# A change to a kernel

A Trainium2 kernel in Tile for eight cores. Each change is traced through the code before it is run; then its result is given, and at the end why.

## The inputs

From the reference program:

~~~python
kernel_name = 'mk_flamingo_gated_d1_seqx_r8_65349a'
~~~

The reference program's inputs, by name, type and shape, before any split over the cores:

~~~text
x: bfloat16 [32, 128, 128]
ctx_1024: bfloat16 [32, 128, 128]
mask_BxS2_ff0: bfloat16 [32, 128]
g_xattn: bfloat16 [1]
g_ffn: bfloat16 [1]
L0_xattn_wq: bfloat16 [128, 128]
L0_xattn_bq: bfloat16 [128]
L0_xattn_wk: bfloat16 [128, 128]
L0_xattn_bk: bfloat16 [128]
L0_xattn_wv: bfloat16 [128, 128]
L0_xattn_bv: bfloat16 [128]
L0_xattn_wo: bfloat16 [128, 128]
L0_xattn_bo: bfloat16 [128]
L0_ffn_gate_w: bfloat16 [128, 8]
L0_ffn_w1: bfloat16 [8, 128, 512]
L0_ffn_w3: bfloat16 [8, 128, 512]
L0_ffn_w2: bfloat16 [8, 512, 128]
~~~

## The kernel

This version passes the check below.

~~~python
import numpy as np
import ml_dtypes
import concourse.bass as bass
from concourse import mybir
from concourse.libnrt import PhysicalAddress, get_dma_mask_from_physical, logical_to_physical_core_id
AX = ("core_a", "core_b", "hbm")
BF = mybir.dt.bfloat16
F32 = mybir.dt.float32
U32 = mybir.dt.uint32
ALU = mybir.AluOpType
ACT = mybir.ActivationFunctionType
NB, S, D, H, DK, E, F = 4, 128, 128, 16, 8, 8, 512
NC = F // 128
def input_shard_spec():
    return {"x": (AX, None, None), "ctx_1024": (AX, None, None), "mask_BxS2_ff0": (AX, None)}
def send_mask(src, dst):
    full = get_dma_mask_from_physical(src, dst)
    engines = [i for i in range(16) if full >> i & 1]
    if len(engines) > 8:
        engines = engines[::2]
    return sum(1 << i for i in engines)
def constants():
    i = np.arange(128)
    window = (np.abs(i[:, None] - i[None, :]) <= 32) | (i[:, None] < 16) | (i[None, :] < 16)
    keep = window.astype(np.float32)
    cb = np.concatenate([np.eye(128), keep], 1).astype(ml_dtypes.bfloat16)
    hm = ((i[:, None] // 8) % 4 == np.arange(4)[None, :]).astype(np.float32)
    io = np.tile(np.arange(8, dtype=np.float32), (128, 1))
    cf = np.concatenate([np.eye(128, dtype=np.float32), hm, io], 1).astype(np.float32)
    return cb, cf
def kernel(tc, ins, outs):
    nc = tc.nc
    out = outs[0]
    ov = out.rearrange("(r b) t d -> b t r d", b=NB)
    cb_np, cf_np = constants()
    cb_d, cf_d = nc.inline_tensor(cb_np, name="const_bf"), nc.inline_tensor(cf_np, name="const_f32")
    V, A, P, T, SP = nc.vector, nc.scalar, nc.gpsimd, nc.tensor, nc.sync
    with (
        tc.sbuf_pool(name="const", bufs=1) as cst,
        tc.sbuf_pool(name="work", bufs=3) as wk,
        tc.psum_pool(name="big", bufs=5) as pbig,
        tc.psum_pool(name="misc", bufs=3) as pmisc,
    ):
        def sb(shape, dt, name):
            return cst.tile(shape, dt, name=name)
        X = [sb([128, 2, D], BF, f"X{h}") for h in range(2)]
        C = sb([128, NB, D], BF, "C")
        CB, CF = sb([128, 256], BF, "CB"), sb([128, 140], F32, "CF")
        WQ, WK, WV, WO = (sb([128, 128], BF, n) for n in ("WQ", "WK", "WV", "WO"))
        GW, MK = sb([128, 8], BF, "GW"), sb([128, NB], BF, "MK")
        BQ, BK, BV = (sb([128, 1], BF, n) for n in ("BQ", "BK", "BV"))
        BO, GG = sb([1, 128], BF, "BO"), sb([128, 2], BF, "GG")
        W1, W3 = sb([128, E, F], BF, "W1"), sb([128, E, F], BF, "W3")
        W2 = sb([128, E, NC, D], BF, "W2")
        xv = ins["x"].rearrange("b t d -> t b d")
        SP.dma_start(out=X[0][:], in_=xv[:, 0:2])
        A.dma_start(out=C[:], in_=ins["ctx_1024"].rearrange("b t d -> t b d"))
        SP.dma_start(out=CB[:], in_=cb_d[:])
        A.dma_start(out=WK[:], in_=ins["L0_xattn_wk"][:])
        P.dma_start(out=BK[:], in_=ins["L0_xattn_bk"][:].unsqueeze(1))
        SP.dma_start(out=X[1][:], in_=xv[:, 2:4])
        A.dma_start(out=WV[:], in_=ins["L0_xattn_wv"][:])
        SP.dma_start(out=WQ[:], in_=ins["L0_xattn_wq"][:])
        P.dma_start(out=MK[:], in_=ins["mask_BxS2_ff0"].rearrange("b s -> s b"))
        SP.dma_start(out=BQ[:], in_=ins["L0_xattn_bq"][:].unsqueeze(1))
        SP.dma_start(out=CF[:], in_=cf_d[:])
        P.dma_start(out=GG[:, 0:1], in_=ins["g_xattn"][:].unsqueeze(0).broadcast_to([128, 1]))
        P.dma_start(out=GG[:, 1:2], in_=ins["g_ffn"][:].unsqueeze(0).broadcast_to([128, 1]))
        SP.dma_start(out=WO[:], in_=ins["L0_xattn_wo"][:])
        SP.dma_start(out=BV[:], in_=ins["L0_xattn_bv"][:].unsqueeze(1))
        SP.dma_start(out=BO[:], in_=ins["L0_xattn_bo"][:].unsqueeze(0))
        SP.dma_start(out=GW[:], in_=ins["L0_ffn_gate_w"][:])
        for lo, hi in ((0, 2), (2, 8)):
            SP.dma_start(out=W1[:, lo:hi], in_=ins["L0_ffn_w1"][lo:hi].rearrange("e d f -> d e f"))
            SP.dma_start(out=W3[:, lo:hi], in_=ins["L0_ffn_w3"][lo:hi].rearrange("e d f -> d e f"))
            SP.dma_start(out=W2[:, lo:hi], in_=ins["L0_ffn_w2"][lo:hi].rearrange("e (p c) d -> p e c d", c=NC))
        IDB, WM = CB[:, 0:128], CB[:, 128:256]
        IDF, HM, IOT = CF[:, 0:128], CF[:, 128:132], CF[:, 132:140]
        HALF, ONES, warm = sb([128, 2], F32, "HALF"), sb([1, 128], BF, "ONES"), sb([128, 2], F32, "warm")
        V.memset(HALF[:], -0.5)
        V.memset(ONES[:], 1.0)
        A.activation(warm[:], HALF[:], ACT.Exp)
        CT, XT = sb([128, NB, 128], BF, "CT"), sb([128, NB, 128], BF, "XT")
        KT, QT = sb([128, NB, 128], BF, "KT"), sb([128, NB, 128], BF, "QT")
        QX, VX = sb([128, NB, 4, 128], BF, "QX"), sb([128, NB, H, DK + 1], BF, "VX")
        XN = sb([128, NB, D], BF, "XN")
        st, mv, rs = sb([128, NB, 6], F32, "st"), sb([128, NB, 2], F32, "mv"), sb([128, NB], F32, "rs")
        TG, EM, TGH = sb([128, 2], F32, "TG"), sb([128, NB], F32, "EM"), sb([128, 1], F32, "TGH")
        def rstd(dst, var):
            P.tensor_scalar(dst, var, 1e-5, None, ALU.add)
            P.tensor_tensor(dst, dst, HALF[:, 0:dst.shape[1]], ALU.pow)
        for h in range(2):
            for b in (2 * h, 2 * h + 1):
                V.bn_stats(st[:, b], X[h][:, b - 2 * h])
                V.bn_aggr(mv[:, b], st[:, b])
            rstd(rs[:, 2 * h:2 * h + 2], mv[:, 2 * h:2 * h + 2, 1])
        ct_ps = pmisc.tile([128, NB, 128], BF, name="ct_ps", tag="m")
        for b in range(NB):
            T.transpose(ct_ps[:, b], C[:, b], IDB)
        A.copy(CT[:], ct_ps[:])
        k_ps = pbig.tile([128, NB, 128], F32, name="k_ps", tag="b")
        T.matmul(k_ps[:], WK[:], CT[:], start=True, stop=True)
        A.activation(KT[:], k_ps[:], ACT.Identity, bias=BK[:])
        for h in range(2):
            hb = slice(2 * h, 2 * h + 2)
            xt_ps = pmisc.tile([128, 2, 128], BF, name="xt_ps", tag="m")
            for b in (2 * h, 2 * h + 1):
                V.tensor_scalar(XN[:, b], X[h][:, b - 2 * h], mv[:, b, 0:1], rs[:, b:b + 1], ALU.subtract, ALU.mult)
                T.transpose(xt_ps[:, b - 2 * h], XN[:, b], IDB)
            V.tensor_copy(XT[:, hb], xt_ps[:])
            q_ps = pbig.tile([128, 2, 128], F32, name="q_ps", tag="b")
            T.matmul(q_ps[:], WQ[:], XT[:, hb], start=True, stop=True)
            A.activation(QT[:, hb], q_ps[:], ACT.Identity, bias=BQ[:])
            for v in range(4):
                V.tensor_scalar(QX[:, hb, v], QT[:, hb], HM[:, v:v + 1], None, ALU.mult)
        A.activation(EM[:], MK[:], ACT.Exp)
        v_ps = pbig.tile([128, NB, 128], F32, name="v_ps", tag="b")
        for b in range(NB):
            T.matmul(v_ps[:, b], CT[:, b], WV[:], start=True, stop=True)
        for b in range(NB):
            V.tensor_scalar(VX[:, b, :, 0:DK], v_ps[:, b].rearrange("p (h k) -> p h k", h=H), EM[:, b:b + 1], None, ALU.mult)
        P.tensor_copy(VX[:, :, :, DK], EM[:].unsqueeze(2).broadcast_to([128, NB, H]))
        X1, BVB = sb([128, NB, D], F32, "XRES"), sb([128, 128], BF, "BVB")
        BR, WOF, GWF = sb([128, 128], F32, "BR"), sb([128, 128], F32, "WOF"), sb([128, 8], F32, "GWF")
        def residual():
            A.activation(TG[:], GG[:], ACT.Tanh)
            P.tensor_scalar(TGH[:], TG[:, 1:2], 0.5, None, ALU.mult)
            P.tensor_copy(BVB[:], BV[:].broadcast_to([128, 128]))
            P.tensor_copy(WOF[:], WO[:])
            P.tensor_copy(GWF[:], GW[:])
            b_ps = pmisc.tile([128, 128], F32, name="b_ps", tag="m")
            T.matmul(b_ps[:], BVB[:], WO[:], start=True, stop=False)
            T.matmul(b_ps[:], ONES[:], BO[:], start=False, stop=True)
            V.tensor_scalar(BR[:], b_ps[:], TG[:, 0:1], None, ALU.mult)
            for h in range(2):
                P.tensor_tensor(X1[:, 2 * h:2 * h + 2], X[h][:], BR[:].unsqueeze(1).broadcast_to([128, 2, 128]), ALU.add)
        RD = sb([128, NB, H], F32, "RD")
        ACC, ACC2 = sb([128, NB, D], F32, "ACC"), sb([128, NB, D], F32, "ACC2")
        NT, GWT = sb([128, NB, 128], BF, "NT"), sb([128, NB, E], F32, "GWT")
        PT = {}
        last_exp = None
        def scores(b):
            nonlocal last_exp
            PT[b] = wk.tile([128, 4, 4, 128], BF, name="PT")
            for g in range(4):
                s_ps = pbig.tile([128, 4, 128], F32, name="s_ps", tag="b")
                rows = slice(32 * g, 32 * g + 32)
                T.matmul(s_ps[:], KT[rows, b], QX[rows, b], start=True, stop=True)
                last_exp = A.activation(PT[b][:, g], s_ps[:], ACT.Exp, scale=float(1.0 / np.sqrt(DK)))
                V.tensor_tensor(PT[b][:, g], PT[b][:, g], WM.unsqueeze(1).broadcast_to([128, 4, 128]), ALU.mult)
        def attend(b):
            fp = pmisc.tile([128, 512], F32, name="fp", tag="m")
            o_ps = fp[:, 0:144].rearrange("p (h k) -> p h k", h=H)
            ot_ps, w_ps, n_ps, l_ps = fp[:, 144:272], fp[:, 272:400], fp[:, 0:128], fp[:, 400:408]
            for h in range(H):
                T.matmul(o_ps[:, h], PT[b][:, h // 4, h % 4], VX[:, b, h], start=True, stop=True)
            V.reciprocal(RD[:, b], o_ps[:, :, DK])
            O = wk.tile([128, H, DK], F32, name="O")
            V.tensor_tensor(O[:], o_ps[:, :, 0:DK], RD[:, b].unsqueeze(2).broadcast_to([128, H, DK]), ALU.mult)
            T.transpose(ot_ps, O[:].rearrange("p h k -> p (h k)"), IDF)
            OT = wk.tile([128, 128], F32, name="OT")
            V.tensor_copy(OT[:], ot_ps)
            T.matmul(w_ps, OT[:], WOF[:], start=True, stop=True)
            V.scalar_tensor_tensor(ACC[:, b], w_ps, TG[:, 0:1], X1[:, b], ALU.mult, ALU.add)
            st2, mv2, rs2 = (wk.tile([128, n], F32, name=f"ln{n}") for n in (6, 2, 1))
            V.bn_stats(st2[:], ACC[:, b])
            V.bn_aggr(mv2[:], st2[:])
            rstd(rs2[:], mv2[:, 1:2])
            N2 = wk.tile([128, 128], F32, name="N2")
            V.tensor_scalar(N2[:], ACC[:, b], mv2[:, 0:1], rs2[:], ALU.subtract, ALU.mult)
            T.transpose(n_ps, N2[:], IDF)
            V.tensor_copy(NT[:, b], n_ps)
            NTF = wk.tile([128, 128], F32, name="NTF")
            V.tensor_copy(NTF[:], n_ps)
            T.matmul(l_ps, NTF[:], GWF[:], start=True, stop=True)
            lg, top = wk.tile([128, 8], F32, name="lg"), wk.tile([128, 8], F32, name="top")
            idx, idf = wk.tile([128, 8], U32, name="idx"), wk.tile([128, 2], F32, name="idf")
            V.tensor_copy(lg[:], l_ps)
            V.max(top[:], lg[:])
            V.max_index(idx[:], top[:], lg[:])
            P.tensor_copy(idf[:], idx[:, 0:2])
            dl, th, ww = (wk.tile([128, n], F32, name=nm) for n, nm in ((1, "dl"), (1, "th"), (2, "ww")))
            P.tensor_tensor(dl[:], top[:, 0:1], top[:, 1:2], ALU.subtract)
            A.activation(th[:], dl[:], ACT.Tanh, scale=0.5)
            P.tensor_scalar(ww[:, 0:1], th[:], 1.0, TGH[:], ALU.add, ALU.mult)
            P.tensor_tensor(ww[:, 1:2], TG[:, 1:2], ww[:, 0:1], ALU.subtract)
            g0, g1 = wk.tile([128, 8], F32, name="g0"), wk.tile([128, 8], F32, name="g1")
            P.tensor_scalar(g0[:], IOT, idf[:, 0:1], ww[:, 0:1], ALU.is_equal, ALU.mult)
            P.tensor_scalar(g1[:], IOT, idf[:, 1:2], ww[:, 1:2], ALU.is_equal, ALU.mult)
            P.tensor_tensor(GWT[:, b], g0[:], g1[:], ALU.add)
        scores(0)
        residual()
        scores(1)
        attend(0)
        scores(2)
        attend(1)
        scores(3)
        attend(2)
        attend(3)
        G = [sb([128, 8, D], BF, f"G{b}") for b in range(NB)]
        for b in range(NB):
            P.memset(G[b][:], 0.0)
        R = cst.tile([128, NB, D], BF, name="R")
        with tc.collective(replica_groups=[list(range(8))], shared_outs=[g[:] for g in G], sems=NB) as cc:
            for b in range(NB):
                for e in range(E):
                    h1 = pbig.tile([128, NC, 128], F32, name="h1", tag="b")
                    h3 = pbig.tile([128, NC, 128], F32, name="h3", tag="b")
                    w1v = W1[:, e].rearrange("d (p c) -> d c p", c=NC)
                    w3v = W3[:, e].rearrange("d (p c) -> d c p", c=NC)
                    for c in range(NC):
                        T.matmul(h1[:, c], w1v[:, c], NT[:, b], start=True, stop=True)
                    for c in range(NC):
                        T.matmul(h3[:, c], w3v[:, c], NT[:, b], start=True, stop=True)
                    sl = wk.tile([128, NC, 128], BF, name="sl")
                    with tc.issue_after(last_exp.ins):
                        A.activation(sl[:], h1[:], ACT.Silu)
                    hh = wk.tile([128, NC, 128], BF, name="hh")
                    V.tensor_tensor(hh[:], h3[:], sl[:], ALU.mult)
                    y = pmisc.tile([128, 128], F32, name="y", tag="m")
                    for c in range(NC):
                        T.matmul(y[:], hh[:, c], W2[:, e, c], start=(c == 0), stop=(c == NC - 1))
                    if e % 2 == 0:
                        V.scalar_tensor_tensor(ACC[:, b], y[:], GWT[:, b, e:e + 1], ACC[:, b], ALU.mult, ALU.add)
                    else:
                        ya = wk.tile([128, 128], F32, name="ya")
                        dst = ACC2[:, b] if e == 1 else ya[:]
                        A.activation(dst, y[:], ACT.Copy, scale=GWT[:, b, e:e + 1])
                        if e > 1:
                            P.tensor_tensor(ACC2[:, b], ACC2[:, b], ya[:], ALU.add)
                V.tensor_tensor(R[:, b], ACC[:, b], ACC2[:, b], ALU.add)
                for arm in tc.SwitchCoreId([mybir.EngineType.Pool]):
                    rank = arm.logical % 8
                    if rank == 0:
                        cc.wait_entry_barrier(synchronizes=[G[b][:]])
                        P.tensor_copy(G[b][:, 0, :], R[:, b])
                        cc.wait_inc(cc.sems[b], 7 * 8, acquire=[G[b][:]])
                    else:
                        root = logical_to_physical_core_id(arm.logical - rank, arm.node_id_4, trn_type="TRN2")
                        pa = PhysicalAddress.from_phys(root, node_id=arm.node_id_4)
                        cc.remote_dma(G[b][:, rank, :], R[:, b], remote_sem=cc.sems[b], pid=pa.pnc,
                                      routing_id=pa.rid, dma_engine_mask=send_mask(arm.pa.phys, root))
                SP.dma_start(out=ov[b], in_=G[b][:])
~~~

## The check

Each version is built for the chip and then run in the instruction-level simulator with its race detector on. The run must end, and the outputs must be finite and agree with the reference within bounds. A version can fail by a data race, a semaphore race, a deadlock, NaN or inf, wrong values, a read of memory that it has not written, or a refusal by the build. The simulator fills memory that was never written with NaN and refuses most reads of bytes that still belong to an earlier tile. Tile gives a tile its slot at its first write; tiles of one tag take their slots in the order in which the code first writes them, while other ready work may be reordered; a deadlock over slots is found when the kernel is built.

## Change 1, to the kernel above

~~~diff
--- before.py
+++ after.py
@@ -22,12 +22,40 @@
 def constants():
     i = np.arange(128)
     window = (np.abs(i[:, None] - i[None, :]) <= 32) | (i[:, None] < 16) | (i[None, :] < 16)
-    keep = window.astype(np.float32)
-    cb = np.concatenate([np.eye(128), keep], 1).astype(ml_dtypes.bfloat16)
+    neg = np.where(window, 0.0, -1e30)
+    cb = np.concatenate([np.eye(128), neg], 1).astype(ml_dtypes.bfloat16)
     hm = ((i[:, None] // 8) % 4 == np.arange(4)[None, :]).astype(np.float32)
     io = np.tile(np.arange(8, dtype=np.float32), (128, 1))
     cf = np.concatenate([np.eye(128, dtype=np.float32), hm, io], 1).astype(np.float32)
     return cb, cf
+class Plan:
+    def __init__(self, slots, hop=0.18):
+        self.ops, self.slots, self.hop = [], slots, hop
+    def op(self, key, eng, us, deps, fn, acq=(), rel=()):
+        self.ops.append((key, eng, us, tuple(deps), fn, tuple(acq), tuple(rel)))
+    def run(self, start):
+        end, free, left = dict(start), {}, list(self.ops)
+        pools = {t: [0.0] * n for t, n in self.slots.items()}
+        while left:
+            best = None
+            for i, (key, eng, us, deps, fn, acq, rel) in enumerate(left):
+                if any(d not in end for d in deps):
+                    continue
+                if any(len(pools[t]) < acq.count(t) for t in acq):
+                    continue
+                t0 = max([free.get(eng, 0.0)] + [end[d] + self.hop for d in deps]
+                         + [sorted(pools[t])[acq.count(t) - 1] + self.hop for t in acq])
+                if best is None or t0 < best[0] - 1e-9:
+                    best = (t0, i)
+            t0, i = best
+            key, eng, us, deps, fn, acq, rel = left.pop(i)
+            for t in acq:
+                pools[t].remove(min(pools[t]))
+            end[key] = free[eng] = t0 + us
+            for t in rel:
+                pools[t].append(end[key])
+            fn()
+        return end
 def kernel(tc, ins, outs):
     nc = tc.nc
     out = outs[0]
@@ -74,170 +102,219 @@
             SP.dma_start(out=W1[:, lo:hi], in_=ins["L0_ffn_w1"][lo:hi].rearrange("e d f -> d e f"))
             SP.dma_start(out=W3[:, lo:hi], in_=ins["L0_ffn_w3"][lo:hi].rearrange("e d f -> d e f"))
             SP.dma_start(out=W2[:, lo:hi], in_=ins["L0_ffn_w2"][lo:hi].rearrange("e (p c) d -> p e c d", c=NC))
-        IDB, WM = CB[:, 0:128], CB[:, 128:256]
+        IDB, NEG = CB[:, 0:128], CB[:, 128:256]
         IDF, HM, IOT = CF[:, 0:128], CF[:, 128:132], CF[:, 132:140]
+        G = [sb([128, 8, D], BF, f"G{b}") for b in range(NB)]
         HALF, ONES, warm = sb([128, 2], F32, "HALF"), sb([1, 128], BF, "ONES"), sb([128, 2], F32, "warm")
         V.memset(HALF[:], -0.5)
         V.memset(ONES[:], 1.0)
         A.activation(warm[:], HALF[:], ACT.Exp)
+        for b in range(NB):
+            V.memset(G[b][:], 0.0)
         CT, XT = sb([128, NB, 128], BF, "CT"), sb([128, NB, 128], BF, "XT")
         KT, QT = sb([128, NB, 128], BF, "KT"), sb([128, NB, 128], BF, "QT")
         QX, VX = sb([128, NB, 4, 128], BF, "QX"), sb([128, NB, H, DK + 1], BF, "VX")
         XN = sb([128, NB, D], BF, "XN")
         st, mv, rs = sb([128, NB, 6], F32, "st"), sb([128, NB, 2], F32, "mv"), sb([128, NB], F32, "rs")
         TG, EM, TGH = sb([128, 2], F32, "TG"), sb([128, NB], F32, "EM"), sb([128, 1], F32, "TGH")
+        X1, BVB = sb([128, NB, D], F32, "XRES"), sb([128, 128], BF, "BVB")
+        BR, WOF, GWF = sb([128, 128], F32, "BR"), sb([128, 128], F32, "WOF"), sb([128, 8], F32, "GWF")
+        RD = sb([128, NB, H], F32, "RD")
+        ACC, ACC2 = sb([128, NB, D], F32, "ACC"), sb([128, NB, D], F32, "ACC2")
+        NT, GWT = sb([128, NB, 128], BF, "NT"), sb([128, NB, E], F32, "GWT")
+        PT = [sb([128, 4, 4, 128], BF, f"PT{b}") for b in range(NB)]
+        R = sb([128, NB, D], BF, "R")
+        SCALE = float(1.0 / np.sqrt(DK))
+        t = {}
+        plan = Plan({"b": 5, "m": 3})
+        op = plan.op
         def rstd(dst, var):
             P.tensor_scalar(dst, var, 1e-5, None, ALU.add)
             P.tensor_tensor(dst, dst, HALF[:, 0:dst.shape[1]], ALU.pow)
-        for h in range(2):
+        def psum(key, pool, tag, shape, dt=F32):
+            t[key] = pool.tile(shape, dt, name=key.rstrip("0123456789_"), tag=tag)
+            return t[key]
+        def bn(h):
             for b in (2 * h, 2 * h + 1):
                 V.bn_stats(st[:, b], X[h][:, b - 2 * h])
+            for b in (2 * h, 2 * h + 1):
                 V.bn_aggr(mv[:, b], st[:, b])
-            rstd(rs[:, 2 * h:2 * h + 2], mv[:, 2 * h:2 * h + 2, 1])
-        ct_ps = pmisc.tile([128, NB, 128], BF, name="ct_ps", tag="m")
-        for b in range(NB):
-            T.transpose(ct_ps[:, b], C[:, b], IDB)
-        A.copy(CT[:], ct_ps[:])
-        k_ps = pbig.tile([128, NB, 128], F32, name="k_ps", tag="b")
-        T.matmul(k_ps[:], WK[:], CT[:], start=True, stop=True)
-        A.activation(KT[:], k_ps[:], ACT.Identity, bias=BK[:])
+        def xn(h):
+            for b in (2 * h, 2 * h + 1):
+                V.tensor_scalar(XN[:, b], X[h][:, b - 2 * h], mv[:, b, 0:1], rs[:, b:b + 1], ALU.subtract, ALU.mult)
+        def xt(h):
+            p = psum(f"xt{h}", pmisc, "m", [128, 2, 128], BF)
+            for b in (2 * h, 2 * h + 1):
+                T.transpose(p[:, b - 2 * h], XN[:, b], IDB)
+        def qx(h):
+            hb = slice(2 * h, 2 * h + 2)
+            for v in range(4):
+                V.tensor_scalar(QX[:, hb, v], QT[:, hb], HM[:, v:v + 1], None, ALU.mult)
+        def ct():
+            p = psum("ct", pmisc, "m", [128, NB, 128], BF)
+            for b in range(NB):
+                T.transpose(p[:, b], C[:, b], IDB)
+        def vmm():
+            p = psum("v", pbig, "b", [128, NB, 128])
+            for b in range(NB):
+                T.matmul(p[:, b], CT[:, b], WV[:], start=True, stop=True)
+        def vx():
+            for b in range(NB):
+                V.tensor_scalar(VX[:, b, :, 0:DK], t["v"][:, b].rearrange("p (h k) -> p h k", h=H), EM[:, b:b + 1], None, ALU.mult)
+        def brow():
+            p = psum("br", pmisc, "m", [128, 128])
+            T.matmul(p[:], BVB[:], WO[:], start=True, stop=False)
+            T.matmul(p[:], ONES[:], BO[:], start=False, stop=True)
+        op("bn0", "V", 0.6, ["x0"], lambda: bn(0))
+        op("rs0", "P", 0.6, ["bn0"], lambda: rstd(rs[:, 0:2], mv[:, 0:2, 1]))
+        op("ct", "T", 0.5, ["c"], ct, ["m"])
+        op("CT", "A", 0.5, ["ct"], lambda: A.copy(CT[:], t["ct"][:]), (), ["m"])
+        op("k", "T", 0.45, ["CT"], lambda: T.matmul(psum("k", pbig, "b", [128, NB, 128])[:], WK[:], CT[:], start=True, stop=True), ["b"])
+        op("KT", "A", 0.55, ["k"], lambda: A.activation(KT[:], t["k"][:], ACT.Identity, bias=BK[:]), (), ["b"])
+        op("bn1", "V", 0.6, ["x1"], lambda: bn(1))
+        op("xn0", "V", 0.45, ["rs0"], lambda: xn(0))
+        op("rs1", "P", 0.6, ["bn1"], lambda: rstd(rs[:, 2:4], mv[:, 2:4, 1]))
+        op("EM", "A", 0.1, ["KT"], lambda: A.activation(EM[:], MK[:], ACT.Exp))
+        op("TG", "A", 0.1, ["EM"], lambda: A.activation(TG[:], GG[:], ACT.Tanh))
         for h in range(2):
             hb = slice(2 * h, 2 * h + 2)
-            xt_ps = pmisc.tile([128, 2, 128], BF, name="xt_ps", tag="m")
-            for b in (2 * h, 2 * h + 1):
-                V.tensor_scalar(XN[:, b], X[h][:, b - 2 * h], mv[:, b, 0:1], rs[:, b:b + 1], ALU.subtract, ALU.mult)
-                T.transpose(xt_ps[:, b - 2 * h], XN[:, b], IDB)
-            V.tensor_copy(XT[:, hb], xt_ps[:])
-            q_ps = pbig.tile([128, 2, 128], F32, name="q_ps", tag="b")
-            T.matmul(q_ps[:], WQ[:], XT[:, hb], start=True, stop=True)
-            A.activation(QT[:, hb], q_ps[:], ACT.Identity, bias=BQ[:])
-            for v in range(4):
-                V.tensor_scalar(QX[:, hb, v], QT[:, hb], HM[:, v:v + 1], None, ALU.mult)
-        A.activation(EM[:], MK[:], ACT.Exp)
-        v_ps = pbig.tile([128, NB, 128], F32, name="v_ps", tag="b")
-        for b in range(NB):
-            T.matmul(v_ps[:, b], CT[:, b], WV[:], start=True, stop=True)
-        for b in range(NB):
-            V.tensor_scalar(VX[:, b, :, 0:DK], v_ps[:, b].rearrange("p (h k) -> p h k", h=H), EM[:, b:b + 1], None, ALU.mult)
-        P.tensor_copy(VX[:, :, :, DK], EM[:].unsqueeze(2).broadcast_to([128, NB, H]))
-        X1, BVB = sb([128, NB, D], F32, "XRES"), sb([128, 128], BF, "BVB")
-        BR, WOF, GWF = sb([128, 128], F32, "BR"), sb([128, 128], F32, "WOF"), sb([128, 8], F32, "GWF")
-        def residual():
-            A.activation(TG[:], GG[:], ACT.Tanh)
-            P.tensor_scalar(TGH[:], TG[:, 1:2], 0.5, None, ALU.mult)
-            P.tensor_copy(BVB[:], BV[:].broadcast_to([128, 128]))
-            P.tensor_copy(WOF[:], WO[:])
-            P.tensor_copy(GWF[:], GW[:])
-            b_ps = pmisc.tile([128, 128], F32, name="b_ps", tag="m")
-            T.matmul(b_ps[:], BVB[:], WO[:], start=True, stop=False)
-            T.matmul(b_ps[:], ONES[:], BO[:], start=False, stop=True)
-            V.tensor_scalar(BR[:], b_ps[:], TG[:, 0:1], None, ALU.mult)
-            for h in range(2):
-                P.tensor_tensor(X1[:, 2 * h:2 * h + 2], X[h][:], BR[:].unsqueeze(1).broadcast_to([128, 2, 128]), ALU.add)
-        RD = sb([128, NB, H], F32, "RD")
-        ACC, ACC2 = sb([128, NB, D], F32, "ACC"), sb([128, NB, D], F32, "ACC2")
-        NT, GWT = sb([128, NB, 128], BF, "NT"), sb([128, NB, E], F32, "GWT")
-        PT = {}
-        last_exp = None
+            if h == 1:
+                op("xn1", "V", 0.45, ["rs1"], lambda: xn(1))
+            op(f"xt{h}", "T", 0.25, [f"xn{h}"], lambda h=h: xt(h), ["m"])
+            op(f"XT{h}", "V", 0.2, [f"xt{h}"], lambda h=h, hb=hb: V.tensor_copy(XT[:, hb], t[f"xt{h}"][:]), (), ["m"])
+            op(f"q{h}", "T", 0.3, [f"XT{h}"], lambda h=h, hb=hb: T.matmul(psum(f"q{h}", pbig, "b", [128, 2, 128])[:], WQ[:], XT[:, hb], start=True, stop=True), ["b"])
+            op(f"QT{h}", "A", 0.36, [f"q{h}", "KT"], lambda h=h, hb=hb: A.activation(QT[:, hb], t[f"q{h}"][:], ACT.Identity, bias=BQ[:]), (), ["b"])
+            op(f"qx{h}", "V", 0.8, [f"QT{h}"], lambda h=h: qx(h))
+        def smask(b, g):
+            T.matmul(psum(f"s{b}_{g}", pbig, "b", [128, 4, 128])[:], IDB, NEG.unsqueeze(1).broadcast_to([128, 4, 128]), start=True, stop=False)
         def scores(b):
-            nonlocal last_exp
-            PT[b] = wk.tile([128, 4, 4, 128], BF, name="PT")
             for g in range(4):
-                s_ps = pbig.tile([128, 4, 128], F32, name="s_ps", tag="b")
                 rows = slice(32 * g, 32 * g + 32)
-                T.matmul(s_ps[:], KT[rows, b], QX[rows, b], start=True, stop=True)
-                last_exp = A.activation(PT[b][:, g], s_ps[:], ACT.Exp, scale=float(1.0 / np.sqrt(DK)))
-                V.tensor_tensor(PT[b][:, g], PT[b][:, g], WM.unsqueeze(1).broadcast_to([128, 4, 128]), ALU.mult)
-        def attend(b):
-            fp = pmisc.tile([128, 512], F32, name="fp", tag="m")
-            o_ps = fp[:, 0:144].rearrange("p (h k) -> p h k", h=H)
-            ot_ps, w_ps, n_ps, l_ps = fp[:, 144:272], fp[:, 272:400], fp[:, 0:128], fp[:, 400:408]
-            for h in range(H):
-                T.matmul(o_ps[:, h], PT[b][:, h // 4, h % 4], VX[:, b, h], start=True, stop=True)
-            V.reciprocal(RD[:, b], o_ps[:, :, DK])
-            O = wk.tile([128, H, DK], F32, name="O")
-            V.tensor_tensor(O[:], o_ps[:, :, 0:DK], RD[:, b].unsqueeze(2).broadcast_to([128, H, DK]), ALU.mult)
-            T.transpose(ot_ps, O[:].rearrange("p h k -> p (h k)"), IDF)
-            OT = wk.tile([128, 128], F32, name="OT")
-            V.tensor_copy(OT[:], ot_ps)
-            T.matmul(w_ps, OT[:], WOF[:], start=True, stop=True)
-            V.scalar_tensor_tensor(ACC[:, b], w_ps, TG[:, 0:1], X1[:, b], ALU.mult, ALU.add)
-            st2, mv2, rs2 = (wk.tile([128, n], F32, name=f"ln{n}") for n in (6, 2, 1))
-            V.bn_stats(st2[:], ACC[:, b])
-            V.bn_aggr(mv2[:], st2[:])
-            rstd(rs2[:], mv2[:, 1:2])
-            N2 = wk.tile([128, 128], F32, name="N2")
-            V.tensor_scalar(N2[:], ACC[:, b], mv2[:, 0:1], rs2[:], ALU.subtract, ALU.mult)
-            T.transpose(n_ps, N2[:], IDF)
-            V.tensor_copy(NT[:, b], n_ps)
-            NTF = wk.tile([128, 128], F32, name="NTF")
-            V.tensor_copy(NTF[:], n_ps)
-            T.matmul(l_ps, NTF[:], GWF[:], start=True, stop=True)
-            lg, top = wk.tile([128, 8], F32, name="lg"), wk.tile([128, 8], F32, name="top")
-            idx, idf = wk.tile([128, 8], U32, name="idx"), wk.tile([128, 2], F32, name="idf")
-            V.tensor_copy(lg[:], l_ps)
-            V.max(top[:], lg[:])
-            V.max_index(idx[:], top[:], lg[:])
-            P.tensor_copy(idf[:], idx[:, 0:2])
-            dl, th, ww = (wk.tile([128, n], F32, name=nm) for n, nm in ((1, "dl"), (1, "th"), (2, "ww")))
-            P.tensor_tensor(dl[:], top[:, 0:1], top[:, 1:2], ALU.subtract)
-            A.activation(th[:], dl[:], ACT.Tanh, scale=0.5)
-            P.tensor_scalar(ww[:, 0:1], th[:], 1.0, TGH[:], ALU.add, ALU.mult)
-            P.tensor_tensor(ww[:, 1:2], TG[:, 1:2], ww[:, 0:1], ALU.subtract)
-            g0, g1 = wk.tile([128, 8], F32, name="g0"), wk.tile([128, 8], F32, name="g1")
-            P.tensor_scalar(g0[:], IOT, idf[:, 0:1], ww[:, 0:1], ALU.is_equal, ALU.mult)
-            P.tensor_scalar(g1[:], IOT, idf[:, 1:2], ww[:, 1:2], ALU.is_equal, ALU.mult)
-            P.tensor_tensor(GWT[:, b], g0[:], g1[:], ALU.add)
-        scores(0)
-        residual()
-        scores(1)
-        attend(0)
-        scores(2)
-        attend(1)
-        scores(3)
-        attend(2)
-        attend(3)
-        G = [sb([128, 8, D], BF, f"G{b}") for b in range(NB)]
-        for b in range(NB):
-            P.memset(G[b][:], 0.0)
-        R = cst.tile([128, NB, D], BF, name="R")
+                T.matmul(t[f"s{b}_{g}"][:], KT[rows, b], QX[rows, b], start=False, stop=True)
+        def attn_ops(b):
+            for g in range(4):
+                op(f"mask{b}{g}", "T", 0.3, ["KT"], lambda g=g: smask(b, g), ["b"])
+            op(f"sc{b}", "T", 0.5, [f"mask{b}{g}" for g in range(4)] + [f"qx{b // 2}", "KT"], lambda: scores(b))
+            for g in range(4):
+                op(f"exp{b}{g}", "A", 0.48, [f"sc{b}", "TG"], lambda g=g: A.activation(PT[b][:, g], t[f"s{b}_{g}"][:], ACT.Exp, scale=SCALE), (), ["b"])
+        def attend_ops(b):
+            w = {}
+            def pv():
+                fp = psum(f"fp{b}", pmisc, "m", [128, 512])
+                w["o"] = fp[:, 0:144].rearrange("p (h k) -> p h k", h=H)
+                w["ot"], w["w"], w["n"], w["l"] = fp[:, 144:272], fp[:, 272:400], fp[:, 0:128], fp[:, 400:408]
+                for h in range(H):
+                    T.matmul(w["o"][:, h], PT[b][:, h // 4, h % 4], VX[:, b, h], start=True, stop=True)
+            def tile(n, shape, dt=F32):
+                w[n] = wk.tile(shape, dt, name=n)
+                return w[n][:]
+            k = f"exp{b}3"
+            def seq(name, eng, us, fn, extra=(), acq=(), rel=()):
+                nonlocal k
+                op(f"{name}{b}", eng, us, [k, *extra], fn, acq, rel)
+                k = f"{name}{b}"
+            seq("pv", "T", 0.6, pv, ["VX"], ["m"])
+            seq("rd", "V", 0.17, lambda: V.reciprocal(RD[:, b], w["o"][:, :, DK]))
+            seq("O", "V", 0.2, lambda: V.tensor_tensor(tile("O", [128, H, DK]), w["o"][:, :, 0:DK], RD[:, b].unsqueeze(2).broadcast_to([128, H, DK]), ALU.mult))
+            seq("ot", "T", 0.2, lambda: T.transpose(w["ot"], w["O"][:].rearrange("p h k -> p (h k)"), IDF))
+            seq("OT", "V", 0.2, lambda: V.tensor_copy(tile("OT", [128, 128]), w["ot"]))
+            seq("wo", "T", 0.4, lambda: T.matmul(w["w"], w["OT"][:], WOF[:], start=True, stop=True), ["WOF"])
+            seq("x2", "V", 0.27, lambda: V.scalar_tensor_tensor(ACC[:, b], w["w"], TG[:, 0:1], X1[:, b], ALU.mult, ALU.add), ["X1"])
+            seq("st", "V", 0.2, lambda: V.bn_stats(tile("st2", [128, 6]), ACC[:, b]))
+            seq("mv", "V", 0.08, lambda: V.bn_aggr(tile("mv2", [128, 2]), w["st2"][:]))
+            seq("r2", "P", 0.8, lambda: rstd(tile("rs2", [128, 1]), w["mv2"][:, 1:2]))
+            seq("N2", "V", 0.26, lambda: V.tensor_scalar(tile("N2", [128, 128]), ACC[:, b], w["mv2"][:, 0:1], w["rs2"][:], ALU.subtract, ALU.mult))
+            seq("n", "T", 0.2, lambda: T.transpose(w["n"], w["N2"][:], IDF))
+            seq("NT", "V", 0.2, lambda: V.tensor_copy(NT[:, b], w["n"]))
+            seq("NTF", "V", 0.2, lambda: V.tensor_copy(tile("NTF", [128, 128]), w["n"]))
+            seq("l", "T", 0.15, lambda: T.matmul(w["l"], w["NTF"][:], GWF[:], start=True, stop=True), ["WOF"])
+            seq("lg", "V", 0.08, lambda: V.tensor_copy(tile("lg", [128, 8]), w["l"]), (), (), ["m"])
+            seq("top", "V", 0.08, lambda: V.max(tile("top", [128, 8]), w["lg"][:]))
+            op(f"dl{b}", "P", 0.15, [k], lambda: P.tensor_tensor(tile("dl", [128, 1]), w["top"][:, 0:1], w["top"][:, 1:2], ALU.subtract))
+            seq("idx", "V", 0.08, lambda: V.max_index(tile("idx", [128, 8], U32), w["top"][:], w["lg"][:]))
+            seq("idf", "P", 0.13, lambda: P.tensor_copy(tile("idf", [128, 2]), w["idx"][:, 0:2]))
+            op(f"th{b}", "A", 0.1, [f"dl{b}"], lambda: A.activation(tile("th", [128, 1]), w["dl"][:], ACT.Tanh, scale=0.5))
+            def weights():
+                ww = tile("ww", [128, 2])
+                P.tensor_scalar(ww[:, 0:1], w["th"][:], 1.0, TGH[:], ALU.add, ALU.mult)
+                P.tensor_tensor(ww[:, 1:2], TG[:, 1:2], ww[:, 0:1], ALU.subtract)
+                P.tensor_scalar(tile("g0", [128, 8]), IOT, w["idf"][:, 0:1], ww[:, 0:1], ALU.is_equal, ALU.mult)
+                P.tensor_scalar(tile("g1", [128, 8]), IOT, w["idf"][:, 1:2], ww[:, 1:2], ALU.is_equal, ALU.mult)
+                P.tensor_tensor(GWT[:, b], w["g0"][:], w["g1"][:], ALU.add)
+            seq("gw", "P", 1.3, weights, [f"th{b}", "TGH"])
+        attn_ops(0)
+        op("v", "T", 0.4, ["CT"], vmm, ["b"])
+        op("VX", "V", 1.0, ["v", "EM"], vx, (), ["b"])
+        op("VX1", "P", 0.3, ["EM"], lambda: P.tensor_copy(VX[:, :, :, DK], EM[:].unsqueeze(2).broadcast_to([128, NB, H])))
+        attn_ops(1)
+        op("BVB", "P", 0.23, ["wo"], lambda: P.tensor_copy(BVB[:], BV[:].broadcast_to([128, 128])))
+        op("WOF", "P", 0.4, ["wo"], lambda: (P.tensor_copy(WOF[:], WO[:]), P.tensor_copy(GWF[:], GW[:])))
+        op("TGH", "P", 0.2, ["TG"], lambda: P.tensor_scalar(TGH[:], TG[:, 1:2], 0.5, None, ALU.mult))
+        op("br", "T", 0.3, ["BVB"], brow, ["m"])
+        op("BR", "V", 0.26, ["br", "TG"], lambda: V.tensor_scalar(BR[:], t["br"][:], TG[:, 0:1], None, ALU.mult), (), ["m"])
+        op("X1", "P", 1.3, ["BR"], lambda: [P.tensor_tensor(X1[:, 2 * h:2 * h + 2], X[h][:], BR[:].unsqueeze(1).broadcast_to([128, 2, 128]), ALU.add) for h in range(2)])
+        attend_ops(0)
+        attn_ops(2)
+        attend_ops(1)
+        attn_ops(3)
+        attend_ops(2)
+        attend_ops(3)
+        def expert_ops(b, e):
+            w = {}
+            w1v = W1[:, e].rearrange("d (p c) -> d c p", c=NC)
+            w3v = W3[:, e].rearrange("d (p c) -> d c p", c=NC)
+            def hmm(name, wv):
+                w[name] = pbig.tile([128, NC, 128], F32, name=name, tag="b")
+                for c in range(NC):
+                    T.matmul(w[name][:, c], wv[:, c], NT[:, b], start=True, stop=True)
+            def silu():
+                w["sl"] = wk.tile([128, NC, 128], BF, name="sl")
+                A.activation(w["sl"][:], w["h1"][:], ACT.Silu)
+            def hh():
+                w["hh"] = wk.tile([128, NC, 128], BF, name="hh")
+                V.tensor_tensor(w["hh"][:], w["h3"][:], w["sl"][:], ALU.mult)
+            def ymm():
+                w["y"] = pmisc.tile([128, 128], F32, name="y", tag="m")
+                for c in range(NC):
+                    T.matmul(w["y"][:], w["hh"][:, c], W2[:, e, c], start=(c == 0), stop=(c == NC - 1))
+            n = f"{b}{e}"
+            op(f"h1{n}", "T", 0.27, [f"NT{b}"], lambda: hmm("h1", w1v), ["b"])
+            op(f"h3{n}", "T", 0.27, [f"h1{n}"], lambda: hmm("h3", w3v), ["b"])
+            op(f"sl{n}", "A", 0.48, [f"h1{n}", "exp33"] + ([] if n == "00" else ["sl00"]), silu, (), ["b"])
+            op(f"hh{n}", "V", 0.6, [f"h3{n}", f"sl{n}"], hh, (), ["b"])
+            op(f"y{n}", "T", 0.27, [f"hh{n}"], ymm, ["m"])
+            gw = GWT[:, b, e:e + 1]
+            if e in (0, 2, 4):
+                op(f"z{n}", "V", 0.26, [f"y{n}", f"gw{b}"], lambda: V.scalar_tensor_tensor(ACC[:, b], w["y"][:], gw, ACC[:, b], ALU.mult, ALU.add), (), ["m"])
+            elif e == 7:
+                op(f"z{n}", "V", 0.26, [f"y{n}", f"S{b}"], lambda: V.scalar_tensor_tensor(R[:, b], w["y"][:], gw, ACC[:, b], ALU.mult, ALU.add), (), ["m"])
+            else:
+                def scaled():
+                    w["ya"] = wk.tile([128, 128], F32, name="ya") if e > 1 else None
+                    A.activation(w["ya"][:] if e > 1 else ACC2[:, b], w["y"][:], ACT.Copy, scale=gw)
+                op(f"z{n}", "A", 0.25, [f"y{n}", f"gw{b}"], scaled, (), ["m"])
+                if e > 1:
+                    op(f"a{n}", "P", 0.41, [f"z{n}"], lambda: P.tensor_tensor(ACC2[:, b], ACC2[:, b], w["ya"][:], ALU.add))
+            if e == 6:
+                op(f"S{b}", "P", 0.41, [f"a{n}", f"z{b}4"], lambda: P.tensor_tensor(ACC[:, b], ACC[:, b], ACC2[:, b], ALU.add))
         with tc.collective(replica_groups=[list(range(8))], shared_outs=[g[:] for g in G], sems=NB) as cc:
-            for b in range(NB):
-                for e in range(E):
-                    h1 = pbig.tile([128, NC, 128], F32, name="h1", tag="b")
-                    h3 = pbig.tile([128, NC, 128], F32, name="h3", tag="b")
-                    w1v = W1[:, e].rearrange("d (p c) -> d c p", c=NC)
-                    w3v = W3[:, e].rearrange("d (p c) -> d c p", c=NC)
-                    for c in range(NC):
-                        T.matmul(h1[:, c], w1v[:, c], NT[:, b], start=True, stop=True)
-                    for c in range(NC):
-                        T.matmul(h3[:, c], w3v[:, c], NT[:, b], start=True, stop=True)
-                    sl = wk.tile([128, NC, 128], BF, name="sl")
-                    with tc.issue_after(last_exp.ins):
-                        A.activation(sl[:], h1[:], ACT.Silu)
-                    hh = wk.tile([128, NC, 128], BF, name="hh")
-                    V.tensor_tensor(hh[:], h3[:], sl[:], ALU.mult)
-                    y = pmisc.tile([128, 128], F32, name="y", tag="m")
-                    for c in range(NC):
-                        T.matmul(y[:], hh[:, c], W2[:, e, c], start=(c == 0), stop=(c == NC - 1))
-                    if e % 2 == 0:
-                        V.scalar_tensor_tensor(ACC[:, b], y[:], GWT[:, b, e:e + 1], ACC[:, b], ALU.mult, ALU.add)
-                    else:
-                        ya = wk.tile([128, 128], F32, name="ya")
-                        dst = ACC2[:, b] if e == 1 else ya[:]
-                        A.activation(dst, y[:], ACT.Copy, scale=GWT[:, b, e:e + 1])
-                        if e > 1:
-                            P.tensor_tensor(ACC2[:, b], ACC2[:, b], ya[:], ALU.add)
-                V.tensor_tensor(R[:, b], ACC[:, b], ACC2[:, b], ALU.add)
+            def send(b):
                 for arm in tc.SwitchCoreId([mybir.EngineType.Pool]):
                     rank = arm.logical % 8
                     if rank == 0:
                         cc.wait_entry_barrier(synchronizes=[G[b][:]])
-                        P.tensor_copy(G[b][:, 0, :], R[:, b])
                         cc.wait_inc(cc.sems[b], 7 * 8, acquire=[G[b][:]])
                     else:
                         root = logical_to_physical_core_id(arm.logical - rank, arm.node_id_4, trn_type="TRN2")
                         pa = PhysicalAddress.from_phys(root, node_id=arm.node_id_4)
                         cc.remote_dma(G[b][:, rank, :], R[:, b], remote_sem=cc.sems[b], pid=pa.pnc,
                                       routing_id=pa.rid, dma_engine_mask=send_mask(arm.pa.phys, root))
-                SP.dma_start(out=ov[b], in_=G[b][:])
+                SP.dma_start(out=ov[b][:, 0], in_=R[:, b])
+                SP.dma_start(out=ov[b][:, 1:8], in_=G[b][:, 1:8])
+            for b in range(NB):
+                for e in range(E):
+                    expert_ops(b, e)
+                op(f"send{b}", "P", 1.0, [f"z{b}7"], lambda b=b: send(b))
+            eng = mybir.EngineType
+            with tc.manual_schedule(engines={eng.PE, eng.Activation, eng.DVE, eng.Pool}):
+                plan.run({"x0": 2.5, "c": 3.0, "x1": 4.2, "wo": 6.5})
~~~

### Trace

1. Hunks in order.
 - `constants`: the 0/1 `keep` becomes `neg`, 0 or -1e30, in columns 128:256 of `CB`.
 - `Plan`: a host-side list scheduler. It models tags "b" (5) and "m" (3) and calls each `fn` in modelled time order.
 - Preamble: `G` moves up and is cleared by V; `PT` becomes four const tiles; `R` moves.
 - Attention: each piece becomes an `op`; `smask` plus `scores` replace the multiply by `WM`.
 - Experts: e 0, 2, 4 go to `ACC`; e 1, 3, 5, 6 to `ACC2`; `S` joins them; e 7 writes `R`.
 - Send: root no longer copies `R` into `G[b][:, 0]`; two SP DMAs write `ov[b]`.
 - `manual_schedule` wraps `plan.run`.

2. Mask arithmetic. `smask` computes `IDB.T @ NEG` with NEG repeated over 4 heads: [128, 4, 128] fp32 is 2048 bytes, one bank and 512 columns. Entry (i, v, j) is NEG[i, j], and the window is symmetric. -1e30 is finite in bf16. `scores` adds with `start=False, stop=True`. The mask matmul writes all 512 columns over all four quadrants, which sets the bits of the whole bank, so the score matmul adds, as the Trainium skill's PSUM page states. Exp of about -3.5e29 gives 0. Each row keeps its diagonal and j < 16, so no denominator is empty. Values agree with multiplying by 0/1.

3. Is there a row-tile collision in that bank? The PSUM page warns of concurrent writes from different row tiles into one bank. The mask contracts all 128 rows, thus occupies every row group, including the group the later K=32 score uses. The four scores on four row groups go to four different banks. The two writers share array rows, so they do not form disjoint row tiles; matmuls also complete in program order. Closed.

4. Can the plan starve on "b", making `best` None? Masks depend only on `KT`, and `sc0` needs `qx0`, which needs `q0`'s slot. By hand: bn0 2.68–3.28, ct 3.18–3.68, CT to 4.36, k 4.54–4.99, xt0 to 5.24, KT 5.17–5.72, v 5.24–5.64, XT0 to 5.62, q0 at 5.80. The first mask needs KT + 0.18 = 5.90, so q0 goes first. Then mask00 6.10, mask01 6.40, mask02 6.70, mask03 7.00, br 7.30, mask10 7.60. Now five slots are held by masks 00–03 and 10. qx0 runs 7.18–7.98, sc0 at 8.16, exp00 at 8.84–9.32 frees one.

5. Does q1 get a slot? XT1 ends at 9.29, so q1 is ready at 9.47; the slot opens at 9.50. mask11 also has 9.50; the tie goes to the earlier list entry, q1. QT1 releases at 10.64. `sc1` uses qx0, `sc2` and `sc3` use qx1, which runs 10.82–11.62. No starvation.

6. Can expert tiles starve the masks? `sl` waits for `exp33`, so h1/h3 slots stay held until then. Every mask is ready from 5.90 and listed ahead of every h1, so at any slot a mask wins: mask33 is placed at about 17.42, h100 at about 19.22. After that the b=3 banks are already held, and exp30–33 (19.34–21.26) free them. h3 requires its own h1 already placed, whose `sl` can run. Closed.

7. Do plan releases match real last reads? k/KT, q/QT, v/VX, s/exp, h1/sl, h3/hh, ct/CT, xt/XT, br/BR, y/z, and fp is released by `lg`, which reads columns 400:408 last. Each acquire happens only when a released slot exists, so a tile's predecessor is read earlier in emitted order. PSUM order is acyclic.

8. The `wk` tiles (3 per name) are not modelled. Question: can hh3 be emitted before y0 while y0 waits for an "m" slot freed later on V? fp0, fp1, fp2 hold all "m" slots from 17.86. lg0 runs at about 20.07–20.15 and its slot goes to pv3 (21.72). lg1 runs at about 21.36–21.44. sl00 starts at 21.44, hh00 at 22.10, y00 is ready at 22.88 with lg1's slot free. So lg1 precedes every hh on V.

9. Middle of that stretch: until lg2 one "m" slot cycles y (0.27), hop, z (0.26), hop, near 0.9. y01 comes near 24.3, hh04 near 25.8: the lag stays under three. `sl` is similar: sl03 about 23.2, hh00 22.10. Attention temporaries live one or two steps while batches are 2–4 apart. No cycle is visible, though the end was not traced to the last trip.

10. Undeclared dependencies. `pv` lists `VX` but not `VX1`; VX1 is emitted at 6.18, pv0 at 11.80, and Tile tracks the actual read. `a3` lists only z3, while z1 writes `ACC2` on the same A queue earlier. `S{b}` lists a6 and z4: z5 precedes z6, a5 wins its tie over a6, and z0, z2 precede z4. `z7` waits for `S`. R = y7·g7 + (ACC + ACC2): eight terms, each once. GWF is written in op `WOF`, which `wo` and `l` name.

11. Python closures: `h=h`, `hb=hb`, `g=g`, `b=b` are bound; other `b` and `e` are function arguments. `w["n"]`, `w["o"]`, `w["w"]` do not collide with the tile names "N2", "O", "ww". `psum` keys strip to "s", "fp", "q". Closed.

12. Legality. Pool touches only SBUF in `S`, `rstd` and `weights`. `z7` has one PSUM input and writes bf16 to SBUF, from fp32 operands. Space: `PT` takes 16 KiB in place of 12; small growth.

13. Output. Root: `ov[b][:, 0]` from `R[:, b]`, 1:8 from `G[b][:, 1:8]`, disjoint; `wait_inc(..., 56, acquire=[G])` is traced before the second DMA. `G` is fully written by V before the collective. On ranks 1–7 row 0 is now `R` where it was zero. The passing version leaves zeros there, so a gathered reference cannot be compared on those ranks; only a reference demanding zeros would object, and the comparison is not printed.

14. Semaphores: each `cc.sems[b]` still has seven increments of 8 and one wait of 56. Root's Pool blocks at send0, but senders do not need root's later batches; the same order holds on each core. Details of `manual_schedule` with `SwitchCoreId` are not printed.

15. Weighing: no certain fault. The riskiest new access is the score accumulation onto the mask bank, closed by `start=True, stop=False` on the same slot; next is unmodelled `wk` reuse, closed by lg1 preceding hh00. The residual doubts are row 0 on non-root ranks and late `wk` order. The forecast is a pass.

Verdict before the run: it passes the check (chance of passing: 76 in 100).

### Result

The version passed the check.

## Why change 1 passed

A near version failed with a data race:

~~~text
concourse.bass_interp.WorkerRaceCondition: Worker process crashed during simulation: 1 (exit code 1)
Worker 1 raised bass_rust.RaceCondition: Multi-core race on G0_148: prior op issued by core 0, current op issued by core 3 (detected on core 0)
WRITE(G0_148) without proper synchronization with prior op WRITE(G0_148) which is core 0 Pool instruction #53, but this WRITE is only synchronized with core 0 Pool instructions through #4.
Prior Instruction I-778 :  PL Memset wait:S[DMAHOSTGEN0_88]>=16 out=[dt.bfloat16@G0_148_set:[[1024, 128], [1, 1024]]] mode=Const constant=0  update:S[Pool_88]++1 layer=timed_kernel
[cut]
~~~

From that version to this one:

~~~diff
--- before.py
+++ after.py
@@ -110,4 +110,6 @@
         V.memset(ONES[:], 1.0)
         A.activation(warm[:], HALF[:], ACT.Exp)
+        for b in range(NB):
+            V.memset(G[b][:], 0.0)
         CT, XT = sb([128, NB, 128], BF, "CT"), sb([128, NB, 128], BF, "XT")
         KT, QT = sb([128, NB, 128], BF, "KT"), sb([128, NB, 128], BF, "QT")
@@ -314,6 +316,4 @@
                     expert_ops(b, e)
                 op(f"send{b}", "P", 1.0, [f"z{b}7"], lambda b=b: send(b))
-            for b in range(NB):
-                op(f"G{b}", "P", 0.9, ["gw2"], lambda b=b: P.memset(G[b][:], 0.0))
             eng = mybir.EngineType
             with tc.manual_schedule(engines={eng.PE, eng.Activation, eng.DVE, eng.Pool}):
~~~

The easiest place to break was the clearing of the shared destinations. In this version `V.memset(G[b][:], 0.0)` stands in the preamble, right after the `warm` activation and before `with tc.collective(...)` opens. The peers' `cc.remote_dma(G[b][:, rank, :], ...)` into the root's `G[b]` therefore come after a clear that was traced before the collective.

The near version lacked those two lines. It registered `op(f"G{b}", "P", 0.9, ["gw2"], ...)`, and `plan.run` emitted that `P.memset` inside the collective. Its message names the pair: core 0's Pool `Memset` of `G0_148`, instruction #53, and a write issued by core 3, likely its `remote_dma`, synchronized with core 0's Pool only through #4. So the entry handshake covered core 0's work up to an early point, and the later clear was outside it. The rule that fits the message: where the root sends its peers nothing else, as here, a peer's write is ordered only behind root work that the collective's entry covers.

The sends stay safe on the other side too: `cc.wait_inc(cc.sems[b], 7 * 8, acquire=[G[b][:]])` makes the root's later read in `SP.dma_start(out=ov[b][:, 1:8], in_=G[b][:, 1:8])` wait for 56, seven peers at 8 each. It only declares the count and does not hold Pool.

On a chip. No chip run of this version is shown, and a pass in the simulator leaves that open.

The trace in hindsight. The forecast was right, but the deciding place got half a sentence: step 13's "`G` is fully written by V before the collective", without the peers' side.

Step 14 is false: "Root's Pool blocks at send0". The printed `wait_inc` has no `block_collective=True`, so it executes nothing and holds no engine; later accesses of `G[b]` wait.

Step 7 is loose in "Each acquire happens only when a released slot exists". The pools start at `[0.0] * n`, so the first 5 "b" and 3 "m" acquires follow no release; those tiles have no predecessor, so the step's conclusion stands. Step 8's time for `pv3` is off: at 21.45 it ties with `h301` and is listed first, so the plan places it at 21.45 and not 21.72, which leaves the step's order of `lg1` before `hh00` unchanged.

Step 9 left the tail untraced, and its "m" cycle sums to 0.89 with hops. The pass settles row 0 on non-root ranks, late `wk` order and `SwitchCoreId` under `manual_schedule`, the last having rested on unprinted builder behaviour.

To carry over. When a change moves the clearing of a shared collective destination, check that the clear is traced before the collective opens, since a clear emitted inside it can race with a peer's remote write.
